# Pacing of the indirect gathers on the GpSimd queue in the edge-softmax attention phase

A Trainium2 kernel in raw Bass, reviewed for correctness before it was run.

## The reference

~~~python
import numpy as np
import jax
import jax.numpy as jnp
def _softmax(x, axis=-1):
    return jax.nn.softmax(x, axis=axis)
def _gelu(x):
    return jax.nn.gelu(x, approximate=True)
def _silu(x):
    return jax.nn.silu(x)
def _sigmoid(x):
    return jax.nn.sigmoid(x)
def _layernorm(x, axis=-1, eps=1e-05):
    m = jnp.mean(x, axis=axis, keepdims=True)
    v = jnp.var(x, axis=axis, keepdims=True)
    return (x - m) / jnp.sqrt(v + eps)
def _scatter_add(tgt, idx, src, axis=0):
    return tgt.at[idx].add(src)
def _segment_sum(src, seg, n):
    return jax.ops.segment_sum(src, seg, n)
kernel_name = 'mk_gnn_preln_d4_gnn_r16_cf5529'
def setup_inputs(seed: int=0):
    np.random.seed(seed)
    _w = jnp.asarray
    def _rec_inputs():
        import jax
        import jax.numpy as jnp
        _gk = jax.random.key(seed)
        x = -0.0003713 + 1 * jax.random.normal(jax.random.fold_in(_gk, 1), (3125, 256), jnp.float32)
        src = jax.random.randint(jax.random.fold_in(_gk, 2), (100000,), 0, 3125, jnp.int32)
        dst = jax.random.randint(jax.random.fold_in(_gk, 3), (100000,), 0, 3125, jnp.int32)
        _o = jnp.argsort(dst, stable=True)
        src = src[_o]
        dst = dst[_o]
        edge_attr_64 = 0.000283511 + 1.00007 * jax.random.normal(jax.random.fold_in(_gk, 12), (100000, 64), jnp.float32)
        edge_weight = jax.random.uniform(jax.random.fold_in(_gk, 14), (100000,), jnp.float32, 0.0, 1)
        return (x, src, dst, edge_attr_64, edge_weight)
    x, src, dst, edge_attr_64, edge_weight = _rec_inputs()
    def _L0_gnn_setup():
        import jax, jax.numpy as jnp
        import numpy as np
        N, E = (3125, 50000)
        NFEAT, NHID, NCLASS, HEADS = (256, 256, 64, 4)
        NEG_SLOPE = 0.2
        def gat_conv(x, src, dst, W, a_src, a_dst, b):
            H, C = a_src.shape
            h = (x @ W).reshape(-1, H, C)
            alpha_s = jnp.einsum('nhc,hc->nh', h, a_src)
            alpha_d = jnp.einsum('nhc,hc->nh', h, a_dst)
            e = jax.nn.leaky_relu(alpha_s[src] + alpha_d[dst], NEG_SLOPE)
            m = jax.ops.segment_max(e, dst, num_segments=N)
            ex = jnp.exp(e - m[dst])
            s = jax.ops.segment_sum(ex, dst, num_segments=N)
            alpha = ex / (s[dst] + 1e-16)
            out = jax.ops.segment_sum(h[src] * alpha[:, :, None], dst, num_segments=N)
            return out.reshape(-1, H * C) + b
        key = jax.random.key(seed)
        ks = jax.random.split(key, 12)
        glorot = lambda k, shape: jax.random.normal(k, shape, jnp.float32) * jnp.sqrt(2.0 / (shape[0] + shape[-1]))
        x = jax.random.normal(ks[0], (N, NFEAT), jnp.float32)
        edge_index = jax.random.randint(ks[1], (2, E), 0, N, jnp.int64)
        W1 = glorot(ks[2], (NFEAT, HEADS * NCLASS))
        att_src1 = glorot(ks[3], (HEADS, NCLASS))
        att_dst1 = glorot(ks[4], (HEADS, NCLASS))
        b1 = jnp.zeros((HEADS * NCLASS,), jnp.float32)
        W2 = glorot(ks[5], (NHID, HEADS * NCLASS))
        att_src2 = glorot(ks[6], (HEADS, NCLASS))
        att_dst2 = glorot(ks[7], (HEADS, NCLASS))
        b2 = jnp.zeros((HEADS * NCLASS,), jnp.float32)
        return {'x': x, 'edge_index': edge_index, 'W1': W1, 'att_src1': att_src1, 'att_dst1': att_dst1, 'b1': b1, 'W2': W2, 'att_src2': att_src2, 'att_dst2': att_dst2, 'b2': b2}
    _L0_gnn_all = _L0_gnn_setup()
    _L0_gnn_in = {k: v for k, v in _L0_gnn_all.items() if k in ('W1', 'att_src1', 'att_dst1', 'b1', 'W2', 'att_src2', 'att_dst2', 'b2')}
    del _L0_gnn_all
    def _L1_gnn_setup():
        import jax, jax.numpy as jnp
        import numpy as np
        N_NODES = 3125
        N_EDGES = 50000
        DIM = 256
        HEADS = 8
        DIM_OUT = 32
        key = jax.random.key(seed)
        ks = jax.random.split(key, 9)
        s = 1.0 / np.sqrt(DIM)
        inner = HEADS * DIM_OUT
        return {'x': jax.random.normal(ks[0], (N_NODES, DIM), dtype=jnp.float32), 'Wq': jax.random.uniform(ks[1], (DIM, inner), jnp.float32, -s, s), 'bq': jax.random.uniform(ks[2], (inner,), jnp.float32, -s, s), 'Wk': jax.random.uniform(ks[3], (DIM, inner), jnp.float32, -s, s), 'bk': jax.random.uniform(ks[4], (inner,), jnp.float32, -s, s), 'Wv': jax.random.uniform(ks[5], (DIM, inner), jnp.float32, -s, s), 'bv': jax.random.uniform(ks[6], (inner,), jnp.float32, -s, s), 'src': jax.random.randint(ks[7], (N_EDGES,), 0, N_NODES), 'dst': jax.random.randint(ks[8], (N_EDGES,), 0, N_NODES)}
    _L1_gnn_all = _L1_gnn_setup()
    _L1_gnn_in = {k: v for k, v in _L1_gnn_all.items() if k in ('Wq', 'bq', 'Wk', 'bk', 'Wv', 'bv')}
    del _L1_gnn_all
    def _L2_gnn_setup():
        import jax, jax.numpy as jnp
        import numpy as np
        N_NODES = 25000
        N_EDGES = 18750
        D_NODE = 256
        D_EDGE = 64
        LN_EPS = 0.001
        key = jax.random.key(seed)
        k1, k2, k3, k4 = jax.random.split(key, 4)
        node_features = jax.random.normal(k1, (N_NODES, D_NODE), dtype=jnp.float32)
        edge_index = jax.random.randint(k2, (2, N_EDGES), 0, N_NODES, dtype=jnp.int32)
        edge_features = jax.random.normal(k3, (N_EDGES, D_EDGE), dtype=jnp.float32)
        W = jax.random.normal(k4, (D_NODE + D_EDGE, D_NODE), dtype=jnp.float32) * (1.0 / np.sqrt(D_NODE + D_EDGE))
        b = jnp.zeros((D_NODE,), dtype=jnp.float32)
        gamma = jnp.ones((D_NODE,), dtype=jnp.float32)
        beta = jnp.zeros((D_NODE,), dtype=jnp.float32)
        return {'node_features': node_features, 'edge_index': edge_index, 'edge_features': edge_features, 'W': W, 'b': b, 'gamma': gamma, 'beta': beta}
    _L2_gnn_all = _L2_gnn_setup()
    _L2_gnn_in = {k: v for k, v in _L2_gnn_all.items() if k in ('W', 'b', 'gamma', 'beta')}
    del _L2_gnn_all
    def _L3_gnn_setup():
        import jax, jax.numpy as jnp
        import numpy as np
        N_NODES = 3125
        N_EDGES = 50000
        F_IN = 256
        F_OUT = 64
        HEADS = 4
        LEAKY_ALPHA = 0.2
        key = jax.random.key(seed)
        ks = jax.random.split(key, 8)
        x = jax.random.normal(ks[0], (N_NODES, F_IN), dtype=jnp.float32)
        W = jax.random.normal(ks[1], (HEADS, F_IN, F_OUT), dtype=jnp.float32) * 0.05
        a_self = jax.random.normal(ks[2], (HEADS, F_OUT), dtype=jnp.float32) * 0.05
        a_neigh = jax.random.normal(ks[3], (HEADS, F_OUT), dtype=jnp.float32) * 0.05
        bias = jnp.zeros((HEADS, F_OUT), dtype=jnp.float32)
        adj_val = jnp.ones((N_EDGES,), dtype=jnp.float32)
        edge_row = jax.random.randint(ks[4], (N_EDGES,), 0, N_NODES, dtype=jnp.int32)
        edge_col = jax.random.randint(ks[5], (N_EDGES,), 0, N_NODES, dtype=jnp.int32)
        return {'x': x, 'W': W, 'a_self': a_self, 'a_neigh': a_neigh, 'bias': bias, 'adj_val': adj_val, 'edge_row': edge_row, 'edge_col': edge_col}
    _L3_gnn_all = _L3_gnn_setup()
    _L3_gnn_in = {k: v for k, v in _L3_gnn_all.items() if k in ('W', 'a_self', 'a_neigh', 'bias')}
    del _L3_gnn_all
    return {'x': x, 'src': src, 'dst': dst, 'edge_attr_64': edge_attr_64, 'edge_weight': edge_weight, 'L0_gnn_W1': _L0_gnn_in['W1'], 'L0_gnn_att_src1': _L0_gnn_in['att_src1'], 'L0_gnn_att_dst1': _L0_gnn_in['att_dst1'], 'L0_gnn_b1': _L0_gnn_in['b1'], 'L0_gnn_W2': _L0_gnn_in['W2'], 'L0_gnn_att_src2': _L0_gnn_in['att_src2'], 'L0_gnn_att_dst2': _L0_gnn_in['att_dst2'], 'L0_gnn_b2': _L0_gnn_in['b2'], 'L1_gnn_Wq': _L1_gnn_in['Wq'], 'L1_gnn_bq': _L1_gnn_in['bq'], 'L1_gnn_Wk': _L1_gnn_in['Wk'], 'L1_gnn_bk': _L1_gnn_in['bk'], 'L1_gnn_Wv': _L1_gnn_in['Wv'], 'L1_gnn_bv': _L1_gnn_in['bv'], 'L2_gnn_W': _L2_gnn_in['W'], 'L2_gnn_b': _L2_gnn_in['b'], 'L2_gnn_gamma': _L2_gnn_in['gamma'], 'L2_gnn_beta': _L2_gnn_in['beta'], 'L3_gnn_W': _L3_gnn_in['W'], 'L3_gnn_a_self': _L3_gnn_in['a_self'], 'L3_gnn_a_neigh': _L3_gnn_in['a_neigh'], 'L3_gnn_bias': _L3_gnn_in['bias']}
def reference(x, src, dst, edge_attr_64, edge_weight, L0_gnn_W1, L0_gnn_att_src1, L0_gnn_att_dst1, L0_gnn_b1, L0_gnn_W2, L0_gnn_att_src2, L0_gnn_att_dst2, L0_gnn_b2, L1_gnn_Wq, L1_gnn_bq, L1_gnn_Wk, L1_gnn_bk, L1_gnn_Wv, L1_gnn_bv, L2_gnn_W, L2_gnn_b, L2_gnn_gamma, L2_gnn_beta, L3_gnn_W, L3_gnn_a_self, L3_gnn_a_neigh, L3_gnn_bias):
    import jax
    import jax.numpy as jnp
    def _L0_gnn_ref(x, edge_index, W1, att_src1, att_dst1, b1, W2, att_src2, att_dst2, b2):
        import jax, jax.numpy as jnp
        import numpy as np
        N, E = (3125, 50000)
        NFEAT, NHID, NCLASS, HEADS = (256, 256, 64, 4)
        NEG_SLOPE = 0.2
        def gat_conv(x, src, dst, W, a_src, a_dst, b):
            H, C = a_src.shape
            h = (x @ W).reshape(-1, H, C)
            alpha_s = jnp.einsum('nhc,hc->nh', h, a_src)
            alpha_d = jnp.einsum('nhc,hc->nh', h, a_dst)
            e = jax.nn.leaky_relu(alpha_s[src] + alpha_d[dst], NEG_SLOPE)
            m = jax.ops.segment_max(e, dst, num_segments=N)
            ex = jnp.exp(e - m[dst])
            s = jax.ops.segment_sum(ex, dst, num_segments=N)
            alpha = ex / (s[dst] + 1e-16)
            out = jax.ops.segment_sum(h[src] * alpha[:, :, None], dst, num_segments=N)
            return out.reshape(-1, H * C) + b
        loops = jnp.arange(N, dtype=edge_index.dtype)
        src = jnp.concatenate([edge_index[0], loops])
        dst = jnp.concatenate([edge_index[1], loops])
        x0 = jax.nn.relu(gat_conv(x, src, dst, W1, att_src1, att_dst1, b1))
        x2 = gat_conv(x0, src, dst, W2, att_src2, att_dst2, b2)
        return x2
    def _L1_gnn_ref(x, Wq, bq, Wk, bk, Wv, bv, src, dst):
        import jax, jax.numpy as jnp
        import numpy as np
        N_NODES = 3125
        N_EDGES = 50000
        DIM = 256
        HEADS = 8
        DIM_OUT = 32
        n = x.shape[0]
        q = (x @ Wq + bq).reshape(n, HEADS, DIM_OUT)
        k = (x @ Wk + bk).reshape(n, HEADS, DIM_OUT)
        v = (x @ Wv + bv).reshape(n, HEADS, DIM_OUT)
        scores = jnp.einsum('ehd,ehd->eh', q[src], k[dst]) / jnp.sqrt(jnp.asarray(DIM_OUT, dtype=x.dtype))
        m = jax.ops.segment_max(scores, dst, num_segments=n)
        m = jnp.where(jnp.isfinite(m), m, 0.0)
        e = jnp.exp(scores - m[dst])
        z = jax.ops.segment_sum(e, dst, num_segments=n)
        p = e / jnp.maximum(z[dst], 1e-16)
        out = jax.ops.segment_sum(v[src] * p[:, :, None], dst, num_segments=n)
        return out.reshape(n, HEADS * DIM_OUT)
    def _L2_gnn_ref(node_features, edge_index, edge_features, W, b, gamma, beta):
        import jax, jax.numpy as jnp
        import numpy as np
        N_NODES = 25000
        N_EDGES = 18750
        D_NODE = 256
        D_EDGE = 64
        LN_EPS = 0.001
        source = edge_index[0]
        target = edge_index[1]
        msgs = jnp.concatenate([node_features[source], edge_features], axis=-1)
        msgs = jax.nn.silu(msgs @ W + b)
        out = jax.ops.segment_sum(msgs, target, num_segments=node_features.shape[0])
        mean = jnp.mean(out, axis=-1, keepdims=True)
        var = jnp.mean(jnp.square(out - mean), axis=-1, keepdims=True)
        out = (out - mean) * jax.lax.rsqrt(var + LN_EPS) * gamma + beta
        return out
    def _L3_gnn_ref(x, W, a_self, a_neigh, bias, adj_val, edge_row, edge_col):
        import jax, jax.numpy as jnp
        import numpy as np
        N_NODES = 3125
        N_EDGES = 50000
        F_IN = 256
        F_OUT = 64
        HEADS = 4
        LEAKY_ALPHA = 0.2
        N = x.shape[0]
        feats = jnp.einsum('nf,hfo->hno', x, W)
        s_self = jnp.einsum('hno,ho->hn', feats, a_self)
        s_neigh = jnp.einsum('hno,ho->hn', feats, a_neigh)
        z = s_self[:, edge_row] + s_neigh[:, edge_col]
        e = jnp.where(z > 0, z, LEAKY_ALPHA * z) * adj_val[None, :]
        def seg_softmax(e_h):
            m = jax.ops.segment_max(e_h, edge_row, num_segments=N)
            ex = jnp.exp(e_h - m[edge_row])
            s = jax.ops.segment_sum(ex, edge_row, num_segments=N)
            return ex / s[edge_row]
        alpha = jax.vmap(seg_softmax)(e)
        def aggregate(alpha_h, feat_h):
            return jax.ops.segment_sum(alpha_h[:, None] * feat_h[edge_col], edge_row, num_segments=N)
        out = jax.vmap(aggregate)(alpha, feats) + bias[:, None, :]
        out = jnp.transpose(out, (1, 0, 2)).reshape(N, -1)
        return jax.nn.relu(out)
    edge_index = jnp.stack([src, dst])
    h = jnp.maximum(_layernorm(x, axis=-1), 0.0)
    x = x + _L0_gnn_ref(h, edge_index, L0_gnn_W1, L0_gnn_att_src1, L0_gnn_att_dst1, L0_gnn_b1, L0_gnn_W2, L0_gnn_att_src2, L0_gnn_att_dst2, L0_gnn_b2)
    h = jnp.maximum(_layernorm(x, axis=-1), 0.0)
    x = x + _L1_gnn_ref(h, L1_gnn_Wq, L1_gnn_bq, L1_gnn_Wk, L1_gnn_bk, L1_gnn_Wv, L1_gnn_bv, src, dst)
    h = jnp.maximum(_layernorm(x, axis=-1), 0.0)
    x = x + _L2_gnn_ref(h, edge_index, edge_attr_64, L2_gnn_W, L2_gnn_b, L2_gnn_gamma, L2_gnn_beta)
    h = jnp.maximum(_layernorm(x, axis=-1), 0.0)
    x = x + _L3_gnn_ref(h, L3_gnn_W, L3_gnn_a_self, L3_gnn_a_neigh, L3_gnn_bias, edge_weight, src, dst)
    return x
_drawn_inputs = setup_inputs
def setup_inputs(seed=0):
    import zlib
    import numpy as np
    out = dict(_drawn_inputs(seed))
    spreads = {'L0_gnn_b1': (0.0, 0.1),
     'L0_gnn_b2': (0.0, 0.1),
     'L2_gnn_b': (0.0, 0.1),
     'L2_gnn_gamma': (1.0, 0.2),
     'L2_gnn_beta': (0.0, 0.1),
     'L3_gnn_bias': (0.0, 0.1)}
    factors = {'edge_weight': 8.0,
     'L0_gnn_att_dst1': 54.784,
     'L0_gnn_att_src2': 36.567,
     'L0_gnn_att_dst2': 64.0,
     'L1_gnn_Wq': 8.0,
     'L1_gnn_bq': 64.0,
     'L1_gnn_Wk': 8.0,
     'L1_gnn_bk': 8.0,
     'L3_gnn_a_self': 8.0,
     'L3_gnn_a_neigh': 8.0}
    for name, (base, spread) in spreads.items():
        noise = np.random.default_rng([zlib.crc32(name.encode()), seed]).standard_normal(out[name].shape)
        drawn = base * np.exp(spread * noise) if base else spread * noise
        out[name] = jnp.asarray(drawn.astype(out[name].dtype))
    for name, factor in factors.items():
        out[name] = (out[name] * factor).astype(out[name].dtype)
    return out
~~~

## The kernel before

This version passed the check below.

Parts that the change does not touch are left out, as marked.

~~~python
from contextlib import ExitStack
import concourse.bass as bass
from concourse import mybir
P = 128
ALU = mybir.AluOpType
ACT = mybir.ActivationFunctionType
F32 = mybir.dt.float32
BF16 = mybir.dt.bfloat16
I32 = mybir.dt.int32
U32 = mybir.dt.uint32
AX = mybir.AxisListType
ENG = mybir.EngineType
N, D, E, DE = 3125, 256, 100000, 64
NB = -(-N // P)
NP = NB * P
GX = NB + 1
STEP = 16
HALF = 8
QUAD = 4
T = -(-(E // P + 1) // STEP) * STEP
EP = T * P
U = -(-(T + NB - 1) // STEP) * STEP
UC = -(-U // P)
UP = UC * P
TR = T // UC
TURNS = U // STEP
TAIL = -(-(-(-E // P) + NB - 1 - (TURNS - 1) * STEP) // QUAD)
PADNODE = NP - 1
ACCW = D + 8
TABW = D + 4
MASKW = 3 * P + 1
BUFS = 3
SOON = 3
LATER = T // HALF * (HALF - SOON)
LAPS = TURNS // BUFS
BIG = 1e30
LN_EPS = 1e-5
# ... lines 38 to 47 left out
def gnn_kernel(nc, x_in, src_in, dst_in, attr_in, ew_in, W1, as1, ad1, b1, W2, as2, ad2, b2, Wq, bq, Wk, bk, Wv, bv,
               L2W, L2b, L2g, L2be, L3W, L3as, L3an, L3b, out, upto=99, dumps=None):
    ctx = ExitStack()
    def sb(name, shape, dt=F32, c=ctx):
        return c.enter_context(nc.sbuf_tensor(name, shape, dt))
    def ps(name, shape, c, dt=F32):
        return c.enter_context(nc.psum_tensor(name, shape, dt))
    def dram(name, shape, dt=F32):
        return nc.dram_tensor(name, shape, dt, kind="Internal").ap()
    taken = [0]
    class Phase:
# ... lines 59 to 61 left out
        def sem(self, name):
            s = nc.alloc_semaphore(f"{name}_{taken[0]}")
# ... lines 64 to 110 left out
    attr_copied = nc.alloc_semaphore("attr_copied")
    def transpose_block(eng, out_ps, in_sb):
        return eng.transpose(out_ps, in_sb, ident[0:in_sb.shape[0], 0:in_sb.shape[0]])
    def sort_by_source():
        BLOCKS = T // HALF
        with ExitStack() as c:
# ... lines 117 to 121 left out
            with ExitStack() as c1:
                lo_e = sb("lo_e", [P, T], BF16, c1)
                hi_e = sb("hi_e", [P, T], F32, c1)
                def setup():
# ... lines 126 to 129 left out
                    FULL = E // P - (UC - 1) * TR
# ... lines 131 to 305 left out
            V = ["lot", "base", "pick0", "place0", "rest", "pick1", "place1", "pos", "now"]
            A = ["high", "keep1", "keep0", "recs"]
            M = ["rank0", "compare1", "rank1", "compare0"]
# ... lines 309 to 313 left out
            WB = P + 2 * NB
            HB = HALF // 2
            with ExitStack() as c2:
# ... lines 317 to 330 left out
                LAST = BLOCKS // 2 - 1
# ... lines 332 to 520 left out
    def units(o, tables=False, scatter=0, pad=0):
        od = order[o]
        with ExitStack() as c:
# ... lines 524 to 565 left out
            HT = T // 2
            FIRST = 16
            BEFORE, BEHIND, COLUMN = 64, 96, 128
# ... lines 569 to 767 left out
    def renew(tag, kind, mats, w_ap, vecs=(), guard=0.0, b_aps=(), scores=None, gathered=None, stores=(), columns=None,
              addend=None, counted=None, scatter=0, pad=0):
        M = len(mats)
        H = 8 if kind == "dot_add" else 4
        F = D // H
# ... lines 773 to 775 left out
        CW = F + 2 if gat else F + 1
        width = D + 8 if scores else D
        SETS = 3 if M == 1 else 2
        with ExitStack() as c:
            W = sb(f"rn_w_{tag}", [P, 2, M * width], F32, c)
            B = sb(f"rn_b_{tag}", [P, max(1, len(b_aps)), D], F32, c)
            V = sb(f"rn_v_{tag}", [P, 2, D], F32, c)
            prod = sb(f"rn_prod_{tag}", [P, 2, 2, D], F32, c)
            R = sb(f"rn_r_{tag}", [P, max(1, len(vecs)), D], F32, c)
# ... lines 785 to 816 left out
            PIECE = 5
# ... lines 818 to 1078 left out
                            eng.activation(mats[0][:, b, 0:width], pM[:, slot(b, 0), 0:width], ACT.Copy).then_inc(evac, 1)
                        if kind == "edge_add":
                            if at(5):
                                root(1, i + 5, edge_eps)
                            if at(4):
                                root(0, i + 4, eps)
                        elif norm and at(4):
                            root(0, i + 4, eps)
                @block.tensor
                def _(eng):
                    eng.wait_ge(wl, 16 * n_w)
                    def turn(b):
                        eng.wait_ge(vec, mark["scaled", b])
                        if b >= 2:
                            eng.wait_ge(relued, 2 * (b - 1))
                        for k in range(2):
                            tr = eng.transpose(pT[:, b % 2, k * P:(k + 1) * P], hn[:, b % 3, k * P:(k + 1) * P], ident[:, :])
                        tr.then_inc(turned, 1)
                    def project(b):
                        eng.wait_ge(relued, 2 * b + 2)
                        if b >= SETS:
                            if scores:
                                eng.wait_ge(evac, b - SETS + 1)
                            else:
                                eng.wait_ge(vec, mark[f"out{M - 1}", b - SETS])
                        for m in range(M):
                            for k in range(2):
                                mm = eng.matmul(pM[:, slot(b, m), 0:width], hT[:, b % 2, k, :],
                                                W[:, k, m * width:(m + 1) * width], start=(k == 0), stop=(k == 1))
                        mm.then_inc(done, 1)
                    turn(0)
                    if scores:
                        eng.wait_ge(vec, mark["score_weights", 1])
                    for b in range(NB):
                        if b + 1 < NB:
                            turn(b + 1)
                        project(b)
            ph.end()
    def leave(tag, vec_, guard):
        H, F = 4, DE
        PIECE = 5
        full = N // P
        with ExitStack() as c:
            B = sb(f"lv_b_{tag}", [P, D], F32, c)
            s = sb(f"lv_s_{tag}", [P, NB, H], F32, c)
            ph = Phase()
            loaded, vec, written = ph.sem("lv_loaded"), ph.sem("lv_vector"), ph.sem("lv_written")
            mark = {}
            with nc.Block() as block:
                @block.vector
                def _(eng):
                    st = Steps(vec)
                    own = lambda ins: st.own(eng, ins)
                    heads = lambda lane, bs: acc2[:, lane, bs, 0:H * (F + 1)].rearrange("p b (h f) -> p b h f", h=H)
                    all_ = slice(0, NB)
                    own(eng.tensor_tensor(s[:, :, :], heads(0, all_)[:, :, :, F], heads(1, all_)[:, :, :, F], ALU.add))
                    own(eng.tensor_scalar(s[:, :, :], s[:, :, :], guard, None, ALU.max))
                    own(eng.reciprocal(s[:, :, :], s[:, :, :]))
                    eng.wait_ge(loaded, 16)
                    for b in range(0, NB, PIECE):
                        bs = slice(b, b + PIECE)
                        even, odd = (heads(lane, bs)[:, :, :, 0:F] for lane in range(2))
                        node = node_a[:, bs, 0:D].rearrange("p b (h f) -> p b h f", h=H)
                        own(eng.tensor_tensor(even, even, odd, ALU.add))
                        own(eng.tensor_tensor(even, even, s[:, bs, :].rearrange("p b (h o) -> p b h o", o=1)
                                              .to_broadcast([P, PIECE, H, F]), ALU.mult))
                        own(eng.tensor_tensor(node, even, B[:, :].rearrange("p (b h f) -> p b h f", b=1, h=H)
                                              .to_broadcast([P, PIECE, H, F]), ALU.add))
                        own(eng.scalar_tensor_tensor(out=x_sb[:, bs, :], in0=node_a[:, bs, 0:D], scalar=0.0, in1=x_sb[:, bs, :],
                                                     op0=ALU.max, op1=ALU.add))
                        mark[b] = st.n
                @block.sync
                def _(eng):
                    eng.dma_start(B[:, :], vec_.to_broadcast([P, D])).then_inc(loaded, 16)
                    for b in range(0, NB, PIECE):
                        eng.wait_ge(vec, mark[b])
                        end = min(b + PIECE, full)
                        eng.dma_start(out[b * P:end * P, :].rearrange("(b p) d -> p b d", p=P), x_sb[:, b:end, :])\
                            .then_inc(written, 16)
                    eng.dma_start(out[full * P:N, :], x_sb[0:N - full * P, full, :]).then_inc(written, 16)
                    eng.wait_ge(written, 16 * (NB // PIECE + 1))
            nc.all_engine_barrier()
    class Turn:
        def __init__(self, i, k, bufs=BUFS):
            self.i, self.k, self.bufs = i, k, bufs
            self.n, self.slot, self.lap = i * bufs + k, k % bufs, i + k // bufs
        def plus(self, d):
            return Turn(self.i, self.k + d, self.bufs)
    class Ops:
        def __init__(self, sem, names, lead):
            self.sem, self.names, self.lead = sem, names, lead
            self.place = {n: k + 1 for k, n in enumerate(names)}
            self.k, self.behind = 0, 0
        def at(self, name, turn):
            return (turn.n + self.lead) * len(self.names) + self.place[name]
        def skip(self, *names):
            for n in names:
                assert self.names[self.k] == n, (self.names[self.k], n)
                self.k = (self.k + 1) % len(self.names)
                self.behind += 1
        def did(self, name, instruction):
            assert self.names[self.k] == name, (self.names[self.k], name)
            instruction.then_inc(self.sem, 1 + self.behind)
            self.k, self.behind = (self.k + 1) % len(self.names), 0
        def settle(self, eng):
            eng.sem_inc(self.sem, self.behind)
            self.behind = 0
    def attend(tag, o, table, kind, scatter=0):
        od = order[o]
        H, F = 4, D // 4
        own_max = kind == "self"
        KX = 2 if own_max else 1
        C = 4 * KX
        CW = F + KX
        W = H * CW
        R = H * STEP
        EX = KX * P
        FIRST, BRK = (0, P) if own_max else (None, 0)
        WEIGHT = None if own_max else P + 1
        mask0 = 0 if own_max else P
        MW = 2 * P + 1
        scored = ["y", "leaky", "withself" if own_max else "weigh", "fwd"]
        under = ["end", "top", "under"] + (["firsts"] if own_max else []) + ["shrink"]
        V = (["rescale", "rows0"] + scored + ["rows1", "add0", "add1", "add2", "add3", "col1", "carried", "carry",
             "add4", "add5", "add6", "add7", "rows2", "begin", "full", "bwd", "rows3",
             "add8", "add9", "add10", "add11", "col2", "back"] + under
             + ["add12", "add13", "add14", "add15", "factor"])
        A = (["ext0", "away1", "hot1", "ext1", "away2", "hot2", "ext2", "far_r0", "hot_r0", "away3", "hot3", "ext3", "far_r1", "hot_r1", "exp", "alphas",
              "away0", "hot0", "parts", "picked", "own"] + (["selfs"] if own_max else []))
        M = ["scores", "mm0", "mm1", "mm2", "mm3", "trip1", "mm4", "mm5", "mm6", "mm7", "trip2", "mm8", "mm9", "mm10", "mm11",
             "trip3", "spread0", "trip4", "mm12", "mm13", "mm14", "mm15", "back_turned", "spread1", "joined"]
        with ExitStack() as c:
            ring = sb(f"at_ring_{tag}", [P, BUFS * STEP, TABW], F32, c)
            idx = sb(f"at_idx_{tag}", [P, BUFS, STEP], U32, c)
            nrel = sb(f"at_nrel_{tag}", [P, BUFS, STEP], F32, c)
            masks = sb(f"at_masks_{tag}", [R, BUFS, MW], F32, c)
            totf = sb(f"at_totf_{tag}", [1, BUFS, H, STEP], F32, c)
            totb = sb(f"at_totb_{tag}", [1, BUFS, H, STEP], F32, c)
            tot_last = sb(f"at_totl_{tag}", [1, BUFS], F32, c)
            rows_r = sb(f"at_rr_{tag}", [P, 2, HALF * P], BF16, c)
            hot_r = sb(f"at_hr_{tag}", [P, 2, HALF * P], BF16, c)
            picked = sb(f"at_picked_{tag}", [P, H, STEP], F32, c)
            parts = sb(f"at_parts_{tag}", [P, 3, C, STEP], F32, c)
            logits = sb(f"at_log_{tag}", [R, 3, P], F32, c)
            tops = sb(f"at_tops_{tag}", [R, P], F32, c)
            fwd = sb(f"at_fwd_{tag}", [R, P], F32, c)
            full = sb(f"at_full_{tag}", [R, P], F32, c)
            bwd = sb(f"at_bwd_{tag}", [R, P], F32, c)
            top = sb(f"at_max_{tag}", [R, P], F32, c)
            begin = sb(f"at_begin_{tag}", [R, 1], F32, c)
            end = sb(f"at_end_{tag}", [R, 1], F32, c)
            line_f = sb(f"at_linef_{tag}", [1, H, STEP], F32, c)
            line_b = sb(f"at_lineb_{tag}", [1, H, STEP], F32, c)
            run_f = sb(f"at_runf_{tag}", [1, H, STEP], F32, c)
            run_b = sb(f"at_runb_{tag}", [1, H, STEP], F32, c)
            less = sb(f"at_less_{tag}", [R, EX + 1], F32, c)
            expd = sb(f"at_exp_{tag}", [R, EX + 1], F32, c)
            al = sb(f"at_al_{tag}", [P, KX, H, STEP], F32, c)
            hot = sb(f"at_hot_{tag}", [P, 2, QUAD, P], F32, c)
            rows = sb(f"at_rows_{tag}", [P, 2, QUAD, H, CW], F32, c)
            po = ps(f"at_po_{tag}", [P, 4, 512], c)
            pb_bank = ps(f"at_pb_{tag}", [P, 512], c)
            pb = pb_bank[:, 0:STEP * 3 * C].rearrange("p (u k c) -> p u k c", u=STEP, k=3)
            spare_b = pb_bank[:, 3 * P:4 * P]
            ta = ps(f"at_ta_{tag}", [P, 512], c)
            tt = ps(f"at_tt_{tag}", [P, 512], c)
            pe = ps(f"at_pe_{tag}", [P, KX * R + 2 * H], c)
            factor = pe[:, KX * R + H:KX * R + 2 * H]
            joined = tt[:, 0:P]
            scores_in, spare = ta[0:R, 0:P], ta[:, P:4 * P]
            row1, row3 = tt[0:1, P:P + R], tt[0:1, 2 * P:2 * P + R]
            col2, col4 = tt[0:R, P + R:P + R + 1], tt[0:R, 2 * P + R:2 * P + R + 1]
            row1_h, row3_h = (r.rearrange("o (h u) -> o h u", h=H) for r in (row1, row3))
            line = lambda ap: ap.rearrange("o h u -> o (h u)")
            ph = Phase()
            vec, act, mat, fed, told, cleared = (ph.sem(n) for n in (
                "at_vector", "at_scalar", "at_tensor", "at_fed", "at_told", "at_cleared"))
            landed = [[ph.sem(f"at_landed{s}_{q}") for q in range(4)] for s in range(BUFS)]
            idx_in = [ph.sem(f"at_idx_in{s}") for s in range(BUFS)]
            nrel_in = [ph.sem(f"at_nrel_in{s}") for s in range(BUFS)]
            masks_in = [ph.sem(f"at_masks_in{s}") for s in range(BUFS)]
            rows_in = [ph.sem(f"at_rows_in{h}") for h in range(2)]
            v, s, m = Ops(vec, V, 3), Ops(act, A, 1), Ops(mat, M, 3)
            moving = Scatter(f"at_{tag}", ph, c, scatter) if scatter else None
            def run(eng, step):
                step(Turn(0, -1), False, False, True)
                step(Turn(0, 0), False, True, True)
                with eng.Fori(0, LAPS - 1) as i:
                    for k in range(1, BUFS + 1):
                        step(Turn(i, k), True, True, True)
                step(Turn(LAPS - 1, 1), True, True, True, True)
                step(Turn(LAPS - 1, 2), True, True, False)
                step(Turn(LAPS - 1, 3), True, False, False, True)
            with nc.Block() as block:
                @block.sync
                def _(eng):
                    units_of = lambda t: bass.ds(t.n * STEP, STEP)
                    def feed_idx(t):
                        eng.dma_start(idx[:, t.slot, :], od["oth"][:, units_of(t)]).then_inc(idx_in[t.slot], 16)
                    def feed_nrel(t):
                        eng.dma_start(nrel[:, t.slot, :], od["nrel"][:, units_of(t)]).then_inc(nrel_in[t.slot], 16)
                    def feed_masks(t):
                        for h in range(H):
                            eng.dma_start(masks[h * STEP:(h + 1) * STEP, t.slot, :], od["masks"][units_of(t), mask0:mask0 + MW])\
                                .then_inc(masks_in[t.slot], 16)
                        for w, to in ((0, totf[:, t.slot, :, 1:STEP]), (1, totb[:, t.slot, :, 0:STEP - 1])):
                            eng.dma_start(to, od["totals"][w:w + 1, bass.ds(t.n * STEP + w, STEP - 1)]
                                          .rearrange("w (o u) -> w o u", o=1).to_broadcast([1, H, STEP - 1]))\
                                .then_inc(masks_in[t.slot], 16)
                        eng.dma_start(tot_last[:, t.slot:t.slot + 1], od["totals"][0:1, bass.ds(t.n * STEP + STEP - 1, 1)])\
                            .then_inc(masks_in[t.slot], 16)
                    def feed_rows(t, h):
                        eng.dma_start(rows_r[:, h, :], od["relrow"][bass.ds(t.n * STEP + h * HALF, HALF), :]
                                      .rearrange("(o t) e -> o (t e)", o=1).to_broadcast([P, HALF * P])).then_inc(rows_in[h], 16)
                    for k in range(BUFS):
                        feed_idx(Turn(0, k))
                    for h in range(2):
                        feed_rows(Turn(0, 0), h)
                    feed_masks(Turn(0, 0))
                    feed_nrel(Turn(0, 0))
                    feed_masks(Turn(0, 1))
                    for h in range(2):
                        eng.wait_ge(act, s.at(f"hot_r{h}", Turn(0, -1)))
                        feed_rows(Turn(0, 1), h)
                    def step(t, first):
                        if not first:
                            eng.wait_ge(vec, v.at("shrink", t.plus(-1)))
                        feed_masks(t.plus(2))
                        if not first:
                            eng.wait_ge(act, s.at("hot3", t.plus(-1)))
                        feed_nrel(t.plus(1))
                        eng.wait_ge(mat, m.at("scores", t))
                        feed_idx(t.plus(3))
                        for h in range(2):
                            eng.wait_ge(act, s.at(f"hot_r{h}", t))
                            feed_rows(t.plus(2), h)
                    if moving:
                        moving.feed(eng, 0, 0)
                    step(Turn(0, 0), True)
                    with eng.Fori(0, LAPS - 1) as i:
                        for k in range(1, BUFS + 1):
                            step(Turn(i, k), False)
                    eng.wait_ge(act, s.at("hot3", Turn(LAPS - 1, 0)))
                    feed_nrel(Turn(LAPS - 1, 2))
                    eng.wait_ge(idx_in[0], 16 * (LAPS + 1))
                    if moving:
                        moving.wait(eng, 0, 0)
                @block.gpsimd
                def _(eng):
                    def gather(t, quads):
                        eng.wait_ge(idx_in[t.slot], t.lap * 16 + 16)
                        for q in range(quads):
                            eng.wait_ge(mat, m.at(f"mm{q * QUAD + QUAD - 1}", t.plus(-2)))
                            eng.sem_inc(fed, 1)
                            for u in range(q * QUAD, (q + 1) * QUAD):
                                eng.indirect_dma_start(
                                    out=ring[:, t.slot * STEP + u, :], out_offset=None, in_=table,
                                    in_offset=bass.IndirectOffsetOnAxis(ap=idx[:, t.slot, u:u + 1], axis=0))\
                                    .then_inc(landed[t.slot][q], 16)
                    with eng.Fori(0, LAPS - 1) as i:
                        for k in range(BUFS):
                            gather(Turn(i, k), STEP // QUAD)
                    for k in range(BUFS):
                        gather(Turn(LAPS - 1, k), STEP // QUAD if k < BUFS - 1 else TAIL)
                    if moving:
                        moving.send(eng, 0, 0, range(scatter))
                @block.vector
                def _(eng):
                    done = lambda name, t: eng.wait_ge(vec, v.at(name, t))
                    eng.memset(totf[:, :, :, 0:1], -BIG).then_inc(vec, 1)
                    eng.memset(totb[:, :, :, STEP - 1:STEP], -BIG).then_inc(vec, 1)
                    eng.memset(line_f[:, :, 0:1], -BIG).then_inc(vec, 1)
                    eng.memset(line_b[:, :, STEP - 1:STEP], -BIG).then_inc(vec, 1)
                    eng.sem_inc(vec, 2 * len(V) - 4)
                    for lane in range(2):
                        eng.memset(acc2[:, lane, :, :], 0.0).then_inc(cleared, 1)
                    eng.wait_ge(cleared, 2)
                    def step(t, sums, scores, spreads, short=False):
                        a = t.plus(-1)
                        quads = TAIL if short and not scores else STEP // QUAD
                        brk = masks[:, t.slot, BRK:BRK + P]
                        brk_after = masks[:, t.slot, BRK + P:BRK:-1]
                        tops_in = tops[:, :] if own_max else logits[:, 1, :]
                        gs = []
                        def groups(first, count):
                            if sums:
                                gs.extend(nc.values_load_multi_w_load_instructions(
                                    od["gof"][0:1, bass.ds(a.n * STEP + first, count)], engines=[ENG.DVE], min_val=0, max_val=NB,
                                    skip_runtime_bounds_check_because="the table is clamped to NB on the chip")[1])
                        groups(0, 1)
                        def add(*us):
                            for u in us:
                                if not sums or u >= quads * QUAD:
                                    v.skip(f"add{u}")
                                    continue
                                eng.wait_ge(mat, m.at(f"mm{u}", t))
                                done("rescale" if u < 2 else f"add{u - 2}", t)
                                to = acc2[:, u % 2, bass.ds(gs[u], 1), 0:W]
                                v.did(f"add{u}", eng.tensor_tensor(to, to, po[:, u % 4:u % 4 + 1, 0:W], ALU.add))
                        def weigh_rows(q):
                            if not sums or q >= quads:
                                return v.skip(f"rows{q}")
                            us = slice(q * QUAD, (q + 1) * QUAD)
                            v.did(f"rows{q}", eng.tensor_tensor(
                                rows[:, q % 2, :, :, 0:F],
                                ring[:, a.slot * STEP + q * QUAD:a.slot * STEP + (q + 1) * QUAD, 0:D]
                                .rearrange("p u (h f) -> p u h f", h=H),
                                pe[:, 0:R].rearrange("p (h u) -> p h u", h=H)[:, :, us].rearrange("p h u -> p u h")
                                .rearrange("p u (h o) -> p u h o", o=1).to_broadcast([P, QUAD, H, F]), ALU.mult))
                        if sums:
                            done("factor", a)
                            to = acc2[:, :, bass.ds(gs[0], 1), 0:W].rearrange("p a o (h f) -> p (a o) h f", h=H)
                            v.did("rescale", eng.tensor_tensor(to, to, factor.rearrange("p (a h o) -> p a h o", a=1, o=1).to_broadcast([P, 2, H, CW]),
                                                               ALU.mult))
                            eng.wait_ge(act, s.at("alphas", a))
                        else:
                            v.skip("rescale")
                        weigh_rows(0)
                        groups(1, quads * QUAD - 1)
                        if scores:
                            eng.wait_ge(mat, m.at("scores", t))
                            eng.wait_ge(act, s.at("own", a))
                            v.did("y", eng.tensor_tensor(logits[:, 1, :], scores_in, logits[:, 0, :], ALU.add))
                            done("y", t)
                            v.did("leaky", eng.scalar_tensor_tensor(out=logits[:, 1, :], in0=logits[:, 1, :], scalar=0.2,
                                                                    in1=logits[:, 1, :], op0=ALU.mult, op1=ALU.max))
                            done("leaky", t)
                            eng.wait_ge(masks_in[t.slot], t.lap * (16 * (H + 3)) + 16 * (H + 3))
                            if own_max:
                                eng.wait_ge(act, s.at("selfs", a))
                                v.did("withself", eng.tensor_tensor(tops[:, :], logits[:, 1, :], logits[:, 2, :], ALU.max))
                                done("withself", t)
                            else:
                                v.did("weigh", eng.tensor_tensor(logits[:, 1, :], logits[:, 1, :],
                                                                 masks[:, t.slot, WEIGHT:WEIGHT + P], ALU.mult))
                                done("weigh", t)
                            v.did("fwd", eng.tensor_tensor_scan(fwd[:, :], brk, tops_in, -BIG, ALU.add, ALU.max))
                        else:
                            v.skip(*scored)
                        weigh_rows(1)
                        add(0, 1, 2, 3)
                        if scores:
                            eng.wait_ge(mat, m.at("trip1", t))
                            v.did("col1", copy(eng, line_f[:, :, 1:STEP], row1_h[:, :, 0:STEP - 1]))
                            done("col1", t)
                            v.did("carried", eng.tensor_tensor_scan(line(run_f[:, :, :]), line(totf[:, t.slot, :, :]),
                                                                    line(line_f[:, :, :]), -BIG, ALU.add, ALU.max))
                            done("carried", t)
                            v.did("carry", eng.scalar_tensor_tensor(
                                out=line_f[:, :, 0], in0=run_f[:, :, STEP - 1], scalar=tot_last[:, t.slot:t.slot + 1],
                                in1=row1_h[:, :, STEP - 1], op0=ALU.add, op1=ALU.max))
                        else:
                            v.skip("col1", "carried", "carry")
                        add(4, 5, 6, 7)
                        weigh_rows(2)
                        if scores:
                            eng.wait_ge(mat, m.at("trip2", t))
                            v.did("begin", copy(eng, begin[:, :], col2))
                            done("begin", t)
                            v.did("full", eng.tensor_tensor_scan(full[:, :], brk, tops_in, begin[:, 0:1], ALU.add, ALU.max))
                            done("full", t)
                            v.did("bwd", eng.tensor_tensor_scan(bwd[:, ::-1], brk_after, full[:, ::-1], -BIG,
                                                                ALU.add, ALU.max))
                        else:
                            v.skip("begin", "full", "bwd")
                        weigh_rows(3)
                        add(8, 9, 10, 11)
                        if scores:
                            eng.wait_ge(mat, m.at("trip3", t))
                            v.did("col2", copy(eng, line_b[:, :, 0:STEP - 1], row3_h[:, :, 1:STEP]))
                            done("col2", t)
                            v.did("back", eng.tensor_tensor_scan(
                                line(run_b[:, :, :])[:, ::-1], line(totb[:, t.slot, :, :])[:, ::-1],
                                line(line_b[:, :, :])[:, ::-1], -BIG, ALU.add, ALU.max))
                        else:
                            v.skip("col2", "back")
                        if scores:
                            eng.wait_ge(mat, m.at("trip4", t))
                            v.did("end", copy(eng, end[:, :], col4))
                            done("end", t)
                            v.did("top", eng.tensor_tensor_scan(top[:, ::-1], brk_after, full[:, ::-1], end[:, 0:1],
                                                                ALU.add, ALU.max))
                            done("top", t)
                            v.did("under", eng.tensor_tensor(
                                less[:, 0:EX].rearrange("r (k e) -> r k e", k=KX), logits[:, 1:1 + KX, :],
                                top[:, :].rearrange("r (o e) -> r o e", o=1).to_broadcast([R, KX, P]), ALU.subtract))
                            if own_max:
                                done("under", t)
                                v.did("firsts", eng.tensor_tensor(less[:, P:2 * P], less[:, P:2 * P],
                                                                  masks[:, t.slot, FIRST:FIRST + P], ALU.add))
                            v.did("shrink", eng.tensor_scalar(less[:, EX:EX + 1], begin[:, :], top[:, 0:1], 0.0,
                                                              ALU.subtract, ALU.min))
                        else:
                            v.skip(*under)
                        add(12, 13, 14, 15)
                        if scores:
                            eng.wait_ge(act, s.at("alphas", t))
                            v.did("factor", eng.tensor_scalar(
                                factor, pe[:, KX * R:KX * R + H],
                                od["notfirst"][:, bass.ds(t.n, 1)], None, ALU.max))
                        else:
                            v.skip("factor")
                        if not sums and not scores:
                            v.settle(eng)
                    run(eng, step)
                    done(f"add{TAIL * QUAD - 2}", Turn(LAPS - 1, 3))
                    done(f"add{TAIL * QUAD - 1}", Turn(LAPS - 1, 3))
                @block.tensor
                def _(eng):
                    def step(t, sums, scores, spreads, short=False):
                        a = t.plus(-1)
                        quads = TAIL if short and not scores else STEP // QUAD
                        def reduce(q):
                            for j in range(QUAD):
                                u = q * QUAD + j
                                if not sums or q >= quads:
                                    m.skip(f"mm{u}")
                                    continue
                                if j == 0:
                                    eng.wait_ge(vec, v.at(f"rows{q}", t))
# ... lines 1499 to 1652 left out
    def attend_dot(tag, o, table, k_tab, scatter):
        od = order[o]
        H, F = 8, D // 8
        CW = F + 1
        W = H * CW
        R = H * STEP
        BUF = 2
        PAIRS = STEP // 2
        EVEN = TURNS // BUF - 1
        V = ["prod0", "prod1", "rows0", "dot0", "rows1", "factor", "rescale", "prod2", "prod3", "dot1", "add0", "add1", "add2", "add3",
# ... lines 1663 to 1665 left out
        B = ["rows2", "rows3"]
        A = ["away1", "hot1", "away2", "hot2", "far_r0", "hot_r0", "away3", "hot3", "far_r1", "hot_r1", "exp", "alphas",
             "away0", "hot0"]
        M = ["keys2", "keys3", "mm0", "mm1", "mm2", "mm3", "keys4", "keys5", "mm4", "mm5", "keys6", "keys7", "mm6", "mm7",
# ... lines 1670 to 2368 left out
_INS = ["x", "src", "dst", "edge_attr_64", "edge_weight", "L0_gnn_W1", "L0_gnn_att_src1", "L0_gnn_att_dst1", "L0_gnn_b1",
# ... lines 2370 to 2372 left out
def kernel(**inputs):
# ... lines 2374 to 2378 left out
    for name in _INS:
        a = np.ascontiguousarray(inputs[name])
        arrays[f"in_{name}_dram"] = a
        args.append(nc.dram_tensor(f"in_{name}_dram", a.shape, mybir.dt.from_np(a.dtype), kind="ExternalInput").ap())
    out = nc.dram_tensor("out_dram", (N, D), F32, kind="ExternalOutput").ap()
# ... lines 2384 to 2387 left out
~~~

## The change

The GpSimd queue issues sixteen indirect gathers per turn back to back, and these share the DMA engines with the mask, index and row feeds issued from the sync queue. The change puts a small GpSimd memset into a scratch tile after every gather, so that descriptor generation is spread out and the other transfers can get in between. The scratch tile is read by nobody. Results, waits and semaphore counts are meant to stay as they were.

~~~diff
--- before.py
+++ after.py
@@ -1235,8 +1235,9 @@
             expd = sb(f"at_exp_{tag}", [R, EX + 1], F32, c)
             al = sb(f"at_al_{tag}", [P, KX, H, STEP], F32, c)
             hot = sb(f"at_hot_{tag}", [P, 2, QUAD, P], F32, c)
             rows = sb(f"at_rows_{tag}", [P, 2, QUAD, H, CW], F32, c)
+            pause = sb(f"at_pause_{tag}", [P, P], F32, c)
             po = ps(f"at_po_{tag}", [P, 4, 512], c)
             pb_bank = ps(f"at_pb_{tag}", [P, 512], c)
             pb = pb_bank[:, 0:STEP * 3 * C].rearrange("p (u k c) -> p u k c", u=STEP, k=3)
             spare_b = pb_bank[:, 3 * P:4 * P]
@@ -1334,8 +1335,9 @@
                                 eng.indirect_dma_start(
                                     out=ring[:, t.slot * STEP + u, :], out_offset=None, in_=table,
                                     in_offset=bass.IndirectOffsetOnAxis(ap=idx[:, t.slot, u:u + 1], axis=0))\
                                     .then_inc(landed[t.slot][q], 16)
+                                eng.memset(pause[:, :], 0.0)
                     with eng.Fori(0, LAPS - 1) as i:
                         for k in range(BUFS):
                             gather(Turn(i, k), STEP // QUAD)
                     for k in range(BUFS):
~~~

## The check

The check is the build for the chip, then a run in the instruction-level simulator with its race detector on. The run must end, and the outputs must be finite and agree with the reference within bounds. The ways it can end:

A. it passes
B. a data race: two accesses to the same memory (SBUF, PSUM or DRAM) that nothing orders, a PSUM bank conflict among them
C. a semaphore race: a wait that different increments can meet, or an increment or clear that is not ordered with a wait and can change what the wait sees
D. deadlock or hang: instructions wait on each other for ever, whether the build finds the cycle, the simulator stops, or the run times out
E. NaN or inf turns up in an output or on the way
F. wrong values: finite, but they differ from the reference by more than the check allows
G. a read of memory that was never written or still holds another tile's data, or an access out of bounds
H. the build refuses the kernel: no space, an operand or instruction that the hardware rules do not allow, or a check of the builder such as low-precision accumulation
I. the chip stops the program with an error

## The review, before the run

**Same-engine writes to `pause` (least trusted).** `eng.memset(pause[:, :], 0.0)` has no `then_inc`, and no wait stands between one memset and the next that is tied to the earlier one finishing.
- With E = 100000: T = 784, U = 816, TURNS = 51, LAPS = 17, TAIL = 2.
- The loop issues 16 × 3 × 16 = 768 memsets and the last lap 16 + 16 + 8 = 40. That is 808 writes over the same 512 bytes per partition in each call.
- Every pair is write after write, on one engine, over the same partitions, with the same value. Nothing ever reads the tile.
- The Trainium skill's GPSIMD Engine Reference says the eight cores are not ordered against each other. The hazard it names is a Pool instruction reading partitions that a different core wrote.
- Here core k writes only partitions 16k to 16k+15 each time, so its own instruction order covers the pair.
- The passing kernel relies on program order for repeated writes on TensorE: the `start=(k == 0)` pair accumulates into one PSUM slot with no wait. It shows no such pair on GpSimd or VectorE, where the visible reuses all have waits. A detector that demands a semaphore for any same-engine overlap would report B.

**Other users of the bytes.** `pause` is its own allocation in context `c`, so no live tensor of the phase overlaps it. `ring`, `idx` and `rows` keep their sizes. Tensors of earlier and later phases may share the address. Between them stands the phase end, whose body is not shown. `leave` shows `nc.all_engine_barrier()` in that role, and such a barrier drains each engine. If nothing between the phases drained GpSimd, the last memset could meet the next phase's first write.

**Semaphores.** The memset touches none.
- `landed[t.slot][q]` still gets 4 × 16 = 64 per quad and lap, because the `.then_inc` stays on the gather.
- `eng.sem_inc(fed, 1)` still comes once per quad, ahead of its gathers.
- `idx_in[t.slot]` is still waited at `t.lap * 16 + 16`.
- No new increment can be left over when the phase's semaphores are retired.

**Deadlock.** Nothing waits on the memset and it waits on nothing. The gather's waits (`idx_in` and `mm{q * QUAD + QUAD - 1}` of `t.plus(-2)`) are unchanged, so no edge is added to the wait graph. GpSimd only gets slower.

**Ring reuse.** Turn t overwrites slot t mod 3, last used by turn t−3. That turn is consumed in step t−2, which is exactly the step the gather waits for. Delayed gathers only arrive later, and readers go by `landed`.

**Ports.** A GpSimd memset can contend with VectorE instructions in a two-port mode, which costs time and does not change values. `weigh_rows` takes one SBUF and one PSUM input and is unaffected in meaning.

**Space.** `pause` adds 512 bytes per partition.
- For the `self` kind the tensors of `attend` sum to about 85,200 bytes, 49,920 of them `ring`.
- `acc2`, `x_sb` and `node_a` take roughly 107,000 if shaped as their uses suggest.
- That is about 192,000 of some 213,000 usable bytes. The `Scatter` buffers and constants are not shown, so a small risk stays.

**Operands.** A [128, 128] fp32 memset in SBUF is an ordinary GpSimd instruction. It is not in PSUM, it is aligned, and it uses no loop register. The static address makes it legal inside `Fori` and in the unrolled last lap.

**Uninitialised reads and numerics.** `pause` is never read, so neither NaN fill nor stale data can leave it. No arithmetic on the path to `out` changes, and every wait that guards data is kept.

The open question is how strictly the detector treats repeated same-core writes. Hardware order makes them harmless, and no reader exists.

Chances: A 61%, B 27%, C 1%, D 2%, E 1%, F 1%, G 1%, H 5%, I 1%.

Forecast: A.

## The result

The version failed with a data race.

~~~text
RaceCondition: Single-core race (core 0)
WRITE(at_pause_0a) without proper synchronization with prior op WRITE(at_pause_0a) which is Pool instruction #456, but this WRITE is only synchronized with Pool instructions through #454.
Prior Instruction I-3220 :  PL Memset out=[dt.float32@at_pause_0a_set:[[128, 128], [1, 128]]] mode=Const constant=0 
Current Instruction I-3224 :  PL Memset out=[dt.float32@at_pause_0a_set:[[128, 128], [1, 128]]] mode=Const constant=0 
~~~

## The repair

A later version passed the same check. Against the failing version:

~~~diff
--- before.py
+++ after.py
@@ -1230,19 +1230,19 @@
             line_f = sb(f"at_linef_{tag}", [1, H, STEP], F32, c)
             line_b = sb(f"at_lineb_{tag}", [1, H, STEP], F32, c)
             run_f = sb(f"at_runf_{tag}", [1, H, STEP], F32, c)
             run_b = sb(f"at_runb_{tag}", [1, H, STEP], F32, c)
             less = sb(f"at_less_{tag}", [R, EX + 1], F32, c)
             expd = sb(f"at_exp_{tag}", [R, EX + 1], F32, c)
             al = sb(f"at_al_{tag}", [P, KX, H, STEP], F32, c)
             hot = sb(f"at_hot_{tag}", [P, 2, QUAD, P], F32, c)
             rows = sb(f"at_rows_{tag}", [P, 2, QUAD, H, CW], F32, c)
-            pause = sb(f"at_pause_{tag}", [P, P], F32, c)
+            pause = sb(f"at_pause_{tag}", [P, STEP, P], F32, c)
             po = ps(f"at_po_{tag}", [P, 4, 512], c)
             pb_bank = ps(f"at_pb_{tag}", [P, 512], c)
             pb = pb_bank[:, 0:STEP * 3 * C].rearrange("p (u k c) -> p u k c", u=STEP, k=3)
             spare_b = pb_bank[:, 3 * P:4 * P]
             ta = ps(f"at_ta_{tag}", [P, 512], c)
             tt = ps(f"at_tt_{tag}", [P, 512], c)
             pe = ps(f"at_pe_{tag}", [P, KX * R + 2 * H], c)
             factor = pe[:, KX * R + H:KX * R + 2 * H]
             joined = tt[:, 0:P]
@@ -1254,18 +1254,19 @@
             ph = Phase()
             vec, act, mat, fed, told, cleared = (ph.sem(n) for n in (
                 "at_vector", "at_scalar", "at_tensor", "at_fed", "at_told", "at_cleared"))
             landed = [[ph.sem(f"at_landed{s}_{q}") for q in range(4)] for s in range(BUFS)]
             idx_in = [ph.sem(f"at_idx_in{s}") for s in range(BUFS)]
             nrel_in = [ph.sem(f"at_nrel_in{s}") for s in range(BUFS)]
             masks_in = [ph.sem(f"at_masks_in{s}") for s in range(BUFS)]
             rows_in = [ph.sem(f"at_rows_in{h}") for h in range(2)]
             v, s, m = Ops(vec, V, 3), Ops(act, A, 1), Ops(mat, M, 3)
+            paused = ph.sem("at_paused")
             moving = Scatter(f"at_{tag}", ph, c, scatter) if scatter else None
             def run(eng, step):
                 step(Turn(0, -1), False, False, True)
                 step(Turn(0, 0), False, True, True)
                 with eng.Fori(0, LAPS - 1) as i:
                     for k in range(1, BUFS + 1):
                         step(Turn(i, k), True, True, True)
                 step(Turn(LAPS - 1, 1), True, True, True, True)
                 step(Turn(LAPS - 1, 2), True, True, False)
@@ -1322,27 +1323,29 @@
                     eng.wait_ge(act, s.at("hot3", Turn(LAPS - 1, 0)))
                     feed_nrel(Turn(LAPS - 1, 2))
                     eng.wait_ge(idx_in[0], 16 * (LAPS + 1))
                     if moving:
                         moving.wait(eng, 0, 0)
                 @block.gpsimd
                 def _(eng):
                     def gather(t, quads):
                         eng.wait_ge(idx_in[t.slot], t.lap * 16 + 16)
+                        eng.wait_ge(paused, t.n * STEP + STEP)
                         for q in range(quads):
                             eng.wait_ge(mat, m.at(f"mm{q * QUAD + QUAD - 1}", t.plus(-2)))
                             eng.sem_inc(fed, 1)
                             for u in range(q * QUAD, (q + 1) * QUAD):
                                 eng.indirect_dma_start(
                                     out=ring[:, t.slot * STEP + u, :], out_offset=None, in_=table,
                                     in_offset=bass.IndirectOffsetOnAxis(ap=idx[:, t.slot, u:u + 1], axis=0))\
                                     .then_inc(landed[t.slot][q], 16)
-                                eng.memset(pause[:, :], 0.0)
+                                eng.memset(pause[:, u, :], 0.0).then_inc(paused, 1)
+                    eng.sem_inc(paused, STEP)
                     with eng.Fori(0, LAPS - 1) as i:
                         for k in range(BUFS):
                             gather(Turn(i, k), STEP // QUAD)
                     for k in range(BUFS):
                         gather(Turn(LAPS - 1, k), STEP // QUAD if k < BUFS - 1 else TAIL)
                     if moving:
                         moving.send(eng, 0, 0, range(scatter))
                 @block.vector
                 def _(eng):
~~~

## Which parts matter

Each of these was run through the same check:

- only the part of the repair at lines 1239 to 1239 (from `pause = sb(f"at_pause_{tag}", [P, P], F32, c)`) of the failing version: failed with a data race, as before
- only the part of the repair at lines 1263 to 1263 (from `moving = Scatter(f"at_{tag}", ph, c, scatter) if scatter else None`) of the failing version: failed with a data race, as before
- the repair without its part at lines 1239 to 1239 (from `pause = sb(f"at_pause_{tag}", [P, P], F32, c)`) of the failing version: was refused by the build ("IndexError: too many indices for AP: access pattern is 2-dimensional, but 3 were indexed /   line 2346, in go: f(*args, **kw) /   line 1328, in attend: @block.gpsimd")
- the repair without its part at lines 1331 to 1331 (from `for q in range(quads):`) of the failing version: failed with a data race, as before
- the repair without its part at lines 1339 to 1339 (from `eng.memset(pause[:, :], 0.0)`) of the failing version: deadlocked ("DeadlockException: Deadlock detected! / simulate(): machine quiescent with 5 timeline(s) still parked — deadlock: /   core 0 I-27089: parked on SemWait { wait: SyncWait { sync_type: semaphore, id: 130, ant_name: Some("at_paused_6"), wait_mode: sem_ge_reg, wait_value: None, wait_reg: Some("Pool_tmp_3211") }, receive_overhead_ns: 8 }")

## Why

**The fault.** The failing version allocates one scratch tile, `pause = sb(f"at_pause_{tag}", [P, P], F32, c)`, and after every gather runs `eng.memset(pause[:, :], 0.0)`. That memset carries no `then_inc`. The waits inside `gather` are on `idx_in` and `mat`, and neither tells the Pool queue that an earlier memset has finished.

Each quad issues four gathers, so it issues four memsets over the same `[128, 128]` bytes with no wait between them. With LAPS = 17 and TAIL = 2 there are 16 × 3 × 16 + 40 = 808 such writes in one call of `attend`.

The message names two such memsets, I-3220 and I-3224, with identical outputs. The earlier one is Pool instruction #456. The later one is known to follow Pool instructions only through #454, so nothing orders it after #456. The detector did not accept issue order on the Pool queue as completion, and it did not excuse a write of the same constant.

**What the repair does.** It has three acting parts and one declaration.
- The tile becomes `[P, STEP, P]`, and the write becomes `pause[:, u, :]`. The sixteen memsets of one turn now touch sixteen different slices, so none overlaps another in the same turn.
- Each memset gets `.then_inc(paused, 1)`, and `eng.sem_inc(paused, STEP)` runs once in front.
- Each turn begins with `eng.wait_ge(paused, t.n * STEP + STEP)`.
- `paused = ph.sem("at_paused")` declares the semaphore.

The counts fit. Before turn n the semaphore can reach 16 + 16n, and that total needs every memset of turns 0 to n−1. Turn 0 waits for 16, which the leading increment gives. Turn 50 waits for 816 = 16 + 50 × 16. The short last turn adds 8 more, to 824, and no wait in the changed lines asks for those.

**What the runs decide.**
- The wider tile alone still raced.
- The declaration alone still raced.
- The repair without the turn's wait still raced. Separate slices with increments are not enough, because the next turn writes the same slices again.
- Without the wider tile the build refused `pause[:, u, :]`, since a two-dimensional tile takes no third index.
- Without the part at line 1339, which holds both the counted memset and the leading `sem_inc`, the run deadlocked. In code order the wait stands at the head of `gather`, and nothing anywhere increments `paused`, so the first wait, for 16, can never be met. The tool shows Pool parked on `at_paused_6`.

So the repair as written does not pass without its wider tile, its wait, or the part at line 1339. The runs do not split that part, and none tried the counted waits over one undivided tile.

**Cure or silence.** The repair builds a real order between two writes of one slice. It also makes each turn's gathers wait for the previous turn's memsets. The data did not need it, since no printed line reads `pause`.

Deleting the memset and the tile returns the version that passed. Keeping the two-dimensional tile and waiting before every memset for the one before it should also order the writes; not run.

**Not settled.** The report does not say what gave the detector #454. Starting the semaphore at zero and waiting for `t.n * STEP` fits the same arithmetic, but it was not run, so the need for the leading `sem_inc` by itself is not shown.

## On a chip

Probably only the checker objects: by the code every memset writes zero and no printed line reads `pause`, so late or swapped writes within the phase could not reach `out`. Whether the phase end waits for the last memset before its bytes are reused is not printed. The Trainium skill's GPSIMD Engine Reference adds that core k serves only its own 16 partitions, and that the measured hazard is reading partitions a different core wrote. No run on a chip is shown.

## The review in hindsight

The review found the exact pair, called it the place of least trust, and said what would make it fail: "A detector that demands a semaphore for any same-engine overlap would report B." It then chose A.

The wrong step is resting the forecast on "so its own instruction order covers the pair", closed by "Hardware order makes them harmless, and no reader exists." That answers whether the silicon is harmed, while the race detector asks which wait orders the two writes. The assumption that per-core order counts for the detector was never tied to a line.

Its one supporting precedent was the accumulating matmul pair on TensorE, a different engine. The evidence nearer at hand pointed the other way, and the review noted it: on VectorE and GpSimd "the visible reuses all have waits". Examples are `done("y", t)` before `leaky` rewrites `logits[:, 1, :]`, and `done("rescale" if u < 2 else f"add{u - 2}", t)` before an add into `acc2`. Those pairs also read, so they do not prove the rule for plain writes. But nothing printed showed an unguarded overlap on either engine passing.

The semaphore, deadlock and space checks named no fault that the runs contradict.

## What to carry to other kernels

When a GpSimd, VectorE or ScalarE instruction is added only for its timing, treat its destination as a real buffer and find the wait or explicit drain that orders each write with the previous write to the same bytes, even on one engine and even when the value is constant and never read. Here the Pool queue's issue order did not satisfy the race detector. Rotating over slices only moves the overlap to the next trip: the repair that passed also puts an increment on each write and a wait before a slice is used again. The wait without its increments deadlocked.
